# A change to a kernel

A Trainium2 kernel in Tile. Each change is traced through the code before it is run; then its result is given, and at the end why.

## The inputs

From the reference program:

~~~python
kernel_name = 'mk_metaformer_d2_conv_nchw256_4e482f'
~~~

The reference program's inputs, by name, type and shape:

~~~text
x: float32 [4, 256, 64, 64]
L0_conv_w_off: float32 [27, 256, 3, 3]
L0_conv_b_off: float32 [27]
L0_conv_w_conv: float32 [256, 256, 3, 3]
L0_ffn_U_i: float32 [256, 256]
L0_ffn_V_i: float32 [256, 256]
L0_ffn_b_i: float32 [256]
L0_ffn_U_f: float32 [256, 256]
L0_ffn_V_f: float32 [256, 256]
L0_ffn_b_f: float32 [256]
L0_ffn_U_c: float32 [256, 256]
L0_ffn_V_c: float32 [256, 256]
L0_ffn_b_c: float32 [256]
L0_ffn_U_o: float32 [256, 256]
L0_ffn_V_o: float32 [256, 256]
L0_ffn_b_o: float32 [256]
L1_conv_w: float32 [256, 3]
L1_conv_gamma: float32 [256]
L1_conv_beta: float32 [256]
L1_conv_running_mean: float32 [256]
L1_conv_running_var: float32 [256]
L1_ffn_U_i: float32 [256, 256]
L1_ffn_V_i: float32 [256, 256]
L1_ffn_b_i: float32 [256]
L1_ffn_U_f: float32 [256, 256]
L1_ffn_V_f: float32 [256, 256]
L1_ffn_b_f: float32 [256]
L1_ffn_U_c: float32 [256, 256]
L1_ffn_V_c: float32 [256, 256]
L1_ffn_b_c: float32 [256]
L1_ffn_U_o: float32 [256, 256]
L1_ffn_V_o: float32 [256, 256]
L1_ffn_b_o: float32 [256]
~~~

## The kernel

This version passes the check below. Parts that the changes do not touch are left out, as marked.

~~~python
from contextlib import ExitStack
import numpy as np
import concourse.bass as bass
import concourse.tile as tile
from concourse import bass_isa, mybir
from concourse._compat import with_exitstack
from concourse.bass import ds
from concourse.masks import make_identity
F32 = mybir.dt.float32
I32 = mybir.dt.int32
AF = mybir.ActivationFunctionType
ALU = mybir.AluOpType
AX = mybir.AxisListType
PSUM = bass.MemoryType.PSUM
DRAM = bass.MemoryType.DRAM
P = 128
B, C, H, W = 4, 256, 64, 64
T = H * W
NC = C // P
K = 9
NOM = 27
R = H // 2
NTILE = 2 * W
OC = 8
NB = 8
RING = 40
TX, TY = W + 3, H + 4
NENT = TX * TY
WARM = 16
FIRST = 2
# ... lines 31 to 35 left out
    for _ in range(3):
# ... lines 37 to 42 left out
    st = pool.tile([P, n, 6], F32, name="st", tag=f"st{n}")
# ... lines 44 to 49 left out
def norm_of(nc, pool, st, eps, out=None):
    n = st.shape[1]
    s = pool.tile([P, n], F32, name="lns", tag=f"lns{n}")
    d = pool.tile([P, n], F32, name="lnd", tag=f"lnd{n}")
    v = pool.tile([P, n], F32, name="lnv", tag=f"lnv{n}")
    low = pool.tile([P, n], F32, name="low", tag=f"low{n}")
    nc.vector.tensor_sub(d, st[:, :, 1], st[:, :, 4])
    nc.vector.tensor_add(v, st[:, :, 2], st[:, :, 5])
    nc.vector.tensor_mul(d, d, d)
    nc.vector.tensor_add(s, st[:, :, 1], st[:, :, 4])
    nc.vector.scalar_tensor_tensor(v, d, C / 4.0, v, ALU.mult, ALU.add)
    nc.vector.tensor_scalar(v, v, 1.0 / C, eps, ALU.mult, ALU.add)
    rs = inv_sqrt(nc, pool, v, n)
    nc.vector.scalar_tensor_tensor(low, s, -0.5, rs, ALU.mult, ALU.mult)
    if out is not None:
        nc.vector.tensor_scalar(out[0], s, 0.5, None, ALU.mult)
        nc.vector.tensor_copy(out[1], rs)
    return rs, low
def normalize(nc, out, x, rs, low, j, f=AF.Identity):
    nc.scalar.activation(out, x, f, scale=rs[:, j : j + 1], bias=low[:, j : j + 1])
def prepare(tc, pools, const, wts_, x_in, table):
    after = pools["after"]
# ... lines 72 to 74 left out
    stp, gp, vp, ps_tr, ps_ac, ps_ms, sm, cm_p = (
        pools[n] for n in ("chunk", "square", "v", "tr", "acc", "misc", "small", "cm")
    )
    ring = pools["ring"].rearrange("p n c -> p (n c)")
    tabs = table.rearrange("(i x y) c -> i x y c", i=B, y=TY)
    gr = sm.tile([P, 2, OC, 2 * K], F32, name="gr", tag="gr", bufs=1)
    first = sm.tile([P, 1], F32, name="first", tag="first", bufs=1)
# ... lines 82 to 95 left out
    def turned(even, odd):
        pt = ps_ms.tile([P, 2, NC, P], F32, name="pt", tag=("ms", "ys")[len(count) % 2])
        count.append(0)
        for e, x in enumerate((even, odd)):
            for k in range(NC):
                nc.tensor.transpose(pt[:, e, k], x[:, k * P : (k + 1) * P], ident)
        xt = cm_p.tile([P, 2, NC, P], F32, name="xc", tag="cm")
        nc.scalar.copy(xt, pt)
        return xt
# ... lines 105 to 130 left out
        last = {t[0]: i for i, t in enumerate(todo)}
        done = [o for o in last if (o + 1) * OC < c0 + n or (o + 1) * OC == W == c0 + n]
        for i, (o, e, p, q, pick, es, kx, ky) in enumerate(todo):
# ... lines 134 to 153 left out
    def samples(o, om):
# ... lines 155 to 168 left out
        over = whole.bitcast(F32)
# ... lines 170 to 187 left out
    def keep(o, w):
        for e in range(2):
            nc.sync.dma_start(plan[e * (W // OC) + o], w[:, e])
    def to_table(t0, e, x):
        n = x.shape[1]
        for i in range(B):
            rows = tabs[i, :, 2 + e : 2 + H : 2].rearrange("x y c -> y x c")
            own = x[i * R : (i + 1) * R]
            both = bass.AP(own.tensor, own.offset, [own.ap[0], [C, n - 1], [1, 2 * C]])
# ... lines 197 to 205 left out
    N = len(groups)
    tiles_of, norms = {}, {}
# ... lines 208 to 213 left out
    def stats(g):
        if g < N:
            xs, n = tiles_of[g], groups[g][3]
            rs, low = row_stats(nc, sm, xs, 1e-6)
            norms[g] = [(x[:, j], rs, low, e * n + j) for j in range(n) for e, x in enumerate(xs)]
    def norm(g, n):
        for x, rs, low, j in norms[g][:n]:
            normalize(nc, x, x, rs, low, j)
        del norms[g][:n]
# ... lines 223 to 231 left out
    xt = turned(*(x[:, 0] for x in tiles_of[0]))
    summed, sampled, ready = None, [], []
    for g, (lo, hi, c, n) in enumerate(groups):
# ... lines 235 to 237 left out
        for j in range(n):
# ... lines 239 to 242 left out
            if nxt is not None:
                xt = turned(*(x[:, (j + 1) % n] for x in nxt))
# ... lines 245 to 247 left out
        summed = (c, z, lo, hi)
# ... lines 249 to 255 left out
        ready = []
# ... lines 257 to 262 left out
class InOrder:
    def __init__(self, tc):
        self.tc, self.last = tc, {}
    def __call__(self, ins):
        i = ins.ins
        if i.engine in self.last:
            self.tc.add_manual_dep(
                i,
                self.last[i.engine],
                mybir.DependencyInfo(mybir.DependencyClass.NoSync, mybir.DependencyReason.DATA),
                reason="in order",
            )
        self.last[i.engine] = i.name
class Ordered:
    class Engine:
        def __init__(self, engine, after):
            self.engine, self.after = engine, after
        def __getattr__(self, name):
            op = getattr(self.engine, name)
            def told(*args, **kw):
                ins = op(*args, **kw)
                self.after(ins)
                return ins
            return told
    def __init__(self, nc, after):
        self.nc = nc
        for e in ("tensor", "vector", "scalar", "gpsimd", "sync"):
            setattr(self, e, Ordered.Engine(getattr(nc, e), after))
    def __getattr__(self, name):
        return getattr(self.nc, name)
def lstm_weights(nc, pool, U, V, bias, tag="", late=lambda ins: None):
    Us = pool.tile([P, NC, 3, C], F32, name=f"Us{tag}")
    Vs = pool.tile([P, NC, 3, C], F32, name=f"Vs{tag}")
# ... lines 296 to 302 left out
GATES = (2, 0, 1)
SHARED = ((2, 0), (1,))
def project(nc, G, Us, x, shared=SHARED):
# ... lines 306 to 328 left out
def recur(nc, G, Vs, h, shared=SHARED):
    for gs in shared:
        for g in gs:
            for m in range(NC):
                for k in range(NC):
                    nc.tensor.matmul(
                        G[g][:, m],
                        Vs[:, k, g, m * P : (m + 1) * P],
                        h[:, k],
                        start=False,
                        stop=(g == gs[-1] and m == NC - 1 and k == NC - 1),
                        skip_group_check=True,
                    )
def update(nc, pool, shape, G, bs, h, cell, out):
    tg = pool.tile(shape, F32, name="tg", tag="tg")
    ti = pool.tile(shape, F32, name="ti", tag="ti")
    to = pool.tile(shape, F32, name="to", tag="to")
    hc = pool.tile(shape, F32, name="hc", tag="hc")
    th = pool.tile(shape, F32, name="th", tag="th")
    nc.vector.tensor_mul(hc, h, cell)
    for t, g, f in ((tg, 2, AF.Tanh), (ti, 0, AF.Sigmoid)):
        for m in range(NC):
            nc.scalar.activation(t[:, m], G[g][:, m], f, bias=bs[:, g, m : m + 1])
    nc.vector.tensor_mul(tg, tg, ti)
    nc.vector.tensor_add(cell, hc, tg)
    for m in range(NC):
        nc.scalar.activation(to[:, m], G[1][:, m], AF.Sigmoid, bias=bs[:, 1, m : m + 1])
    nc.scalar.activation(th, cell, AF.Tanh)
    nc.vector.tensor_mul(out, to, th)
def segments(x):
    return x.rearrange("p k (i r) -> p k i r", i=B)
ORDER = [*range(NTILE - WARM, NTILE), *range(NTILE)]
def shift(nc, to, guess):
    to, guess = segments(to), segments(guess)
    nc.vector.memset(to[:, :, :, 0:1], 0.0)
    nc.vector.tensor_copy(to[:, :, :, 1:R], guess[:, :, :, 0 : R - 1])
class Spare:
    def __init__(self):
# ... lines 367 to 378 stand in the diff
            else:
                n += 1
    def empty(self):
        return not any(self.todo.values())
def sample_and_recur(tc, pools, const, wconv, x_in, table, plan, x1, x2, weights, cnt, gate):
    nc = Ordered(tc.nc, pools["after"])
    ident = const[0]
    Us, Vs, bs = weights
    stp, gp, vp, ps_tr, ps_ac, ps_ms, ps_a, ps_b, sm, st, cm_p, yp = (
        pools[n] for n in ("chunk", "square", "v", "tr", "acc", "misc", "ga", "gb", "small", "state", "cm", "y")
    )
    ring = pools["ring"]
    shape = [P, NC, P]
    spare = Spare()
    give = spare.give
    PAIRS = NTILE * K // 2
    STEPS = len(ORDER)
    AHEAD = 5
    def place(n, k=1):
        return ring[:, n % RING : n % RING + k]
    chunk = {}
    def plan_of(c):
        if c not in chunk:
            chunk[c] = stp.tile([P, 5, OC, K], F32, name=f"used{c}", tag="used", bufs=3)
# ... lines 403 to 413 left out
            sq = gp.tile([P, 4 * C], F32, name="square", tag="square")
# ... lines 415 to 423 left out
    def scale(n):
# ... lines 425 to 434 left out
    def turn(n):
        r = rounds[n]
        r["tr"] = ps_tr.tile([P, 2, NC, P], F32, name="tr", tag="tr")
        for i in range(2):
            for k in range(NC):
                nc.tensor.transpose(r["tr"][:, i, k], r["v"][i][:, k * P : (k + 1) * P], ident)
# ... lines 441 to 462 left out
    through = set(range(FIRST))
    def fetch(p):
        n = 2 * p
        if n < NTILE:
            assert n < RING or {n - RING, n - RING + 1} <= through
            nc.sync.dma_start(place(n, 2), x_in[:, ORDER[n] : ORDER[n] + 2])
        elif n % NB == 0:
            assert {*range(n - RING, n - RING + NB)} <= through
            nc.sync.dma_start(place(n, NB), x1[:, ORDER[n] : ORDER[n] + NB])
    sts = {}
    def stat(b):
        if b not in sts:
            sts[b] = [
                sm.tile([P, 2 * NB], F32, name=n, tag=f"{n}b", bufs=4) for n in ("su", "nm", "ss")
            ]
        return sts[b]
    def plus(x, a, b, j):
        su = stat(b)[0]
        nc.vector.scalar_tensor_tensor(x, x, 1.0, a, ALU.mult, ALU.add, accum_out=su[:, j : j + 1])
    def spread(n, k, b, j, slot):
        su, nm, ss = stat(b)
        nc.scalar.activation(nm[:, j : j + k], su[:, j : j + k], AF.Copy, scale=-1.0 / C)
        for i in range(k):
            c = slice(j + i, j + i + 1)
            sq = sm.tile([P, C], F32, name="sq", tag="sqb", bufs=1)
# ... lines 488 to 495 stand in the diff
        b, j = divmod(2 * p, NB)
        for i in range(2):
            plus(x[:, i], a[:, i], b, j + i)
        nc.sync.dma_start(x1[:, ORDER[2 * p] : ORDER[2 * p] + 2], x)
        give("ACT", slot + 1, 1.5, lambda s: spread(2 * p, 2, b, j, s))
    eps = sm.tile([P, 2 * NB], F32, name="epsb", tag="epsb", bufs=1)
    nc.vector.memset(eps[:, 0:NB], 1e-5)
    nc.vector.memset(eps[:, NB:], 1e-6)
    normal = {}
    def norms(b, lo, hi, slot):
        _, nm, ss = stat(b)
        d, v, rs, low = (
            sm.tile([P, 2 * NB], F32, name=n, tag=f"{n}b{b}" if n in keep else f"{n}b", bufs=1 if n in keep else 3)[
                :, lo:hi
            ]
            for keep in (("rs", "low") if b < WARM // NB else (),)
            for n in ("d", "v", "rs", "low")
        )
        def newton():
            nc.vector.tensor_mul(d, rs, rs)
            nc.vector.scalar_tensor_tensor(d, d, -0.5, v, ALU.mult, ALU.mult)
            nc.vector.scalar_tensor_tensor(rs, d, 1.5, rs, ALU.add, ALU.mult)
        def first(slot):
            nc.vector.scalar_tensor_tensor(v, ss[:, lo:hi], 1.0 / C, eps[:, lo:hi], ALU.mult, ALU.add)
            nc.vector.tensor_scalar(
                rs.bitcast(I32), v.bitcast(I32), -0.5, float(0x5F3759DF), ALU.mult, ALU.add
            )
            newton()
            give("DVE", slot, 0.9, second)
        def second(slot):
            newton()
            newton()
            give("DVE", slot, 0.4, last)
        def last(slot):
            nc.vector.tensor_mul(low, nm[:, lo:hi], rs)
            if b < WARM // NB:
                normal[b] = rs, low
            if lo < NB:
# ... lines 534 to 545 stand in the diff
        return lambda: taken[tag] < n
    def normed(b, p, rs, low, slot):
        taken["xn"] += 1
        xn = yp.tile([P, 2, C], F32, name="xn", tag="xn")
        n = b * NB + 2 * p
        for i in range(2):
            normalize(nc, xn[:, i], place(n + i)[:, 0], rs, low, 2 * p + i)
        if n < WARM:
            through.update((n, n + 1))
        give("PE", slot + 1, 0.44, lambda s: turned(n, xn, s), room("ms", 1))
    def turned(n, xn, slot):
        taken["ms"] += 1
        pt = ps_ms.tile([P, 2, NC, P], F32, name="xt", tag="ms")
        for i in range(2):
            for k in range(NC):
                nc.tensor.transpose(pt[:, i, k], xn[:, i, k * P : (k + 1) * P], ident)
        taken["xn"] -= 1
        give("ACT", slot + 1, 0.6, lambda s: kept(n, pt), room("cm", 6))
    cms = {}
    def kept(n, pt):
        taken["cm"] += 1
        cms[n] = cm_p.tile([P, 2, NC, P], F32, name="cm", tag="cm")
        nc.scalar.copy(cms[n], pt)
        taken["ms"] -= 1
    def styled(b, p, slot):
# ... lines 571 to 589 stand in the diff
    pending = []
    def lanes(y):
        nc.vector.tensor_add(gate.lanes, gate.lanes, y)
        pending.pop()
    ys = []
    def summed(y, last, slot):
        assert not pending
        for x in (gate.lanes, y) if not ys else (y,):
            if not ys:
                ys.append(ps_ms.tile([B, 2, C], F32, name="ys", tag="ys"))
            for i in range(2):
                for q in range(2):
                    nc.tensor.matmul(
                        ys[0][:, q],
                        gate.own,
                        x[:, q, i],
                        start=(x is gate.lanes and i + q == 0),
                        stop=(last and i + q == 2),
                        skip_group_check=True,
                    )
        if last:
            give("DVE", slot + 1, 0.6, lambda s: nc.vector.tensor_copy(gate.sum, ys[0]))
    def step_slot(n):
        return START + (9 * n) // 2
    START = 52
    state = {}
    def begin():
        state["cell"] = st.tile(shape, F32, name="cell", tag="cell")
        state["cguess"] = st.tile(shape, F32, name="cguess", tag="cguess")
        state["hguess"] = st.tile(shape, F32, name="hguess", tag="hguess")
        state["h"] = st.tile(shape, F32, name="h", tag="h", bufs=3)
        state["hc"] = st.tile(shape, F32, name="hc", tag="hc")
# ... lines 622 to 624 left out
    G = {}
    def project_part(n, gs):
# ... lines 627 to 630 left out
        else:
            G[n][gs[0]] = ps_b.tile([P, NC, P], F32, name="gb", tag="gb")
# ... lines 633 to 636 left out
    def gates_of(n, gs):
        for g, f in gs:
            name = {2: "tg", 0: "ti", 1: "to"}[g]
            state[name] = st.tile(shape, F32, name=name, tag=name)
            for m in range(NC):
                nc.scalar.activation(state[name][:, m], G[n][g][:, m], f, bias=bs[:, g, m : m + 1])
    def added(n, slot):
        h = state.pop(("h", n))
        taken["ms"] += 1
        ht = ps_ms.tile([P, C], F32, name="ht", tag="ms")
        for k in range(NC):
            nc.tensor.transpose(ht[:, k * P : (k + 1) * P], h[:, k], ident)
        def add(slot):
            b, j = divmod(n, NB)
            plus(place(n)[:, 0], ht, b + 2, NB + j)
            taken["ms"] -= 1
            if j == NB - 1:
                t0 = ORDER[n] - NB + 1
                nc.sync.dma_start(x2[:, t0 : t0 + NB], place(b * NB, NB))
            give("ACT", slot + 1, 0.9, lambda s: spread(n, 1, b + 2, NB + j, s))
        give("DVE", slot + 1, 0.48, add)
    def core(s, engine):
        us = 0.0
        for n in sorted({max(0, (2 * (s - START - d)) // 9 + e) for d in range(5) for e in (0, 1)}):
            if not FIRST <= n < STEPS:
                continue
            at = s - step_slot(n)
            if engine == "PE":
# ... lines 665 to 674 stand in the diff
                    project_part(n + 1, SHARED[at - 2])
                    us += 1.8 if at == 2 else 0.9
                if at == 3 and n >= WARM:
                    give("PE", s, 0.22, lambda slot, n=n: added(n, slot), room("ms", 1))
            if engine == "ACT":
                if at == 1:
                    gates_of(n, ((2, AF.Tanh), (0, AF.Sigmoid)))
                    us += 1.0
                if at == 2:
                    gates_of(n, ((1, AF.Sigmoid),))
                    state["th"] = st.tile(shape, F32, name="th", tag="th")
                    nc.scalar.activation(state["th"], state["c"], AF.Tanh)
                    us += 0.9
            if engine == "DVE":
                if at == 1:
                    nc.vector.tensor_mul(state["tg"], state["tg"], state["ti"])
                    nc.vector.tensor_add(state["c"], state["hc"], state["tg"])
                    us += 0.86
                if at == 2:
                    h = state["hguess"] if n == WARM - 1 else st.tile(shape, F32, name="h", tag="h", bufs=3)
                    nc.vector.tensor_mul(h, state["to"], state["th"])
                    if n >= WARM:
                        state["h", n] = h
                    if n == WARM - 1:
                        h = st.tile(shape, F32, name="h", tag="h", bufs=3)
                        shift(nc, h, state["hguess"])
                        shift(nc, state["cell"], state["cguess"])
                        state["c"] = state["cell"]
                    state["h"] = h
                    if n + 1 < STEPS:
                        state["hc"] = st.tile(shape, F32, name="hc", tag="hc")
# ... lines 706 to 711 stand in the diff
    for n in range(AHEAD):
        gather(n)
# ... lines 714 to 720 stand in the diff
            if p >= NTILE // 2:
                b, q = divmod(2 * p, NB)
                give(
                    "ACT",
                    s + 12,
                    0.9,
                    lambda slot, b=b, q=q // 2: normed(b, q, *normal[b - NTILE // NB], slot),
                    room("xn", 2),
                )
        if 0 <= s - 2 < PAIRS:
            copy(s - 2)
# ... lines 732 to 752 stand in the diff
        nc.vector.tensor_sub(d, end, guess)
        nc.vector.tensor_mul(d, d, d)
        ok = st.tile([P, NC, P], F32, name="ok", tag="th")
        nc.vector.tensor_scalar(
            segments(ok)[:, :, :, 0 : R - 1],
            segments(d)[:, :, :, 0 : R - 1],
            TOL * TOL,
            None,
            ALU.is_le,
            ALU.add,
# ... lines 763 to 769 stand in the diff
    st, cm_p, sm, ps_ms, yp = (pools[n] for n in ("state", "cm", "small", "misc", "y"))
    shape = [P, NC, P]
    ring = pools["ring"][:, 0 : 3 * NB].rearrange("p (b j) c -> p b j c", b=3)
    N, NBATCH = len(ORDER), len(ORDER) // NB
    def load(b):
# ... lines 775 to 805 stand in the diff
            xn = turned.pop((b, p))
            pt = ps_ms.tile([P, 2, NC, P], F32, name="xt", tag="ys")
            for i in range(2):
                for k in range(NC):
                    nc.tensor.transpose(pt[:, i, k], xn[:, i, k * P : (k + 1) * P], ident)
            turned[b, p] = pt
    def keep(b, p):
        if b < NBATCH:
            cms[b, p] = cm_p.tile([P, 2, NC, P], F32, name="cm", tag="cm")
            nc.scalar.copy(cms[b, p], turned.pop((b, p)))
    banks = {}
    def project_half(n, half):
# ... lines 818 to 820 left out
        if half == 0:
            one = ("ga", "gb")[n // 2 % 2]
            banks[n] = {
                g: pools[at].tile([P, NC, 2, P], F32, name=f"g{at}", tag=at)
                for g, at in zip(GATES, ("acc", "tr", one))
            }
        project_two(nc, banks[n], Us, cms[b, p], half)
        if half == 1:
            del cms[b, p]
    def gates_at(n):
        return {g: bank[:, :, n % 2] for g, bank in banks[n - n % 2].items()}
# ... lines 832 to 854 stand in the diff
            nc.tensor.transpose(ht[:, k * P : (k + 1) * P], out[:, k], ident)
        nc.vector.tensor_add(ring[:, b % 3, j], ring[:, b % 3, j], ht)
    def spare(b, j):
        if b == 0:
            for t in {2: (0, 1, 2), 3: (3, 4, 5), 4: (6, 7)}.get(j, ()):
                gated(1, t)
            if j == 4:
                norms(1)
            if j >= 4:
                norm(1, j - 4)
            if j > 4:
                turn(1, j - 5)
                keep(1, j - 5)
            for t in {5: (0, 1), 6: (2, 3, 4), 7: (5, 6, 7)}.get(j, ()):
                gated(2, t)
            return
        if (b, j) == (1, 0):
            turn(1, 3)
            keep(1, 3)
        if j == 0:
            norms(b + 1)
        if 1 <= j <= 4:
            norm(b + 1, j - 1)
        if 2 <= j <= 5:
            turn(b + 1, j - 2)
            keep(b + 1, j - 2)
        for t in {2: (0, 1), 3: (2,), 4: (3,), 5: (4,), 6: (5,), 7: (6, 7)}.get(j, ()):
            gated(b + 2, t)
# ... lines 883 to 889 stand in the diff
            for m in range(NC):
                nc.scalar.activation(t[:, m], G[g][:, m], f, bias=bs[:, g, m : m + 1])
        nc.vector.tensor_mul(tg, tg, ti)
        nc.vector.tensor_add(c, hc, tg)
        nc.scalar.activation(th, c, AF.Tanh)
        nc.vector.tensor_mul(out, to, th)
        h = out
        if n == WARM - 1:
            h = st.tile(shape, F32, name="h", tag="h", bufs=3)
            shift(nc, h, hguess)
            shift(nc, cell, cguess)
            c = cell
# ... lines 902 to 910 stand in the diff
        if j == NB - 1 and b < 2:
            load(b + 3)
# ... lines 913 to 920 stand in the diff
        kp = pools["keep"]
        nc = tc.nc
        self.low = kp.tile([P, NTILE], F32, name="glow", tag="glow")
        self.rs = kp.tile([P, NTILE], F32, name="grs", tag="grs")
        self.mx = kp.tile([P, 2, C], F32, name="gmx", tag="gmx")
        nc.vector.memset(self.mx, -3.0e38)
        self.lanes = kp.tile([P, 2, 2, C], F32, name="lanes", tag="lanes")
        nc.vector.memset(self.lanes, 0.0)
        self.sum = self.lanes[:B, :, 0]
# ... lines 930 to 940 stand in the diff
        NU = NC * 3
        BIG = 3.0e38
        def each(v, n):
            return v.unsqueeze(1).to_broadcast([P, B, n])
        u = wk.tile([P, B, NC, 3], F32, name="u", tag="u")
        mx = wk.tile([P, C], F32, name="mx", tag="mx")
        nc.vector.tensor_max(mx, self.mx[:, 0], self.mx[:, 1])
        pm = ps_ms.tile([P, NC, P], F32, name="pm", tag="ms")
        for k in range(NC):
            nc.tensor.transpose(pm[:, k], mx[:, k * P : (k + 1) * P], ident)
        nc.vector.tensor_reduce(
            u[:, :, :, 1].rearrange("p i k -> p k i"), pm.rearrange("p k (i r) -> p k i r", i=B), AX.X, ALU.max
        )
        pq = ps_ms.tile([P, 2, NC, B], F32, name="pq", tag="ys")
# ... lines 955 to 958 left out
        nc.vector.tensor_scalar(me, pq[:, 0].rearrange("p k i -> p i k"), 1.0 / T, None, ALU.mult)
        va = wk.tile([P, B * NC], F32, name="va", tag="va")
        va3 = va.rearrange("p (i k) -> p i k", i=B)
        nc.vector.scalar_tensor_tensor(va3, me, float(T), me, ALU.mult, ALU.mult)
        nc.vector.tensor_sub(va3, pq[:, 1].rearrange("p k i -> p i k"), va3)
        nc.vector.tensor_scalar(va, va, 1.0 / (T - 1.0), 1e-30, ALU.mult, ALU.max)
        r = inv_sqrt(nc, sm, va, B * NC)
        nc.vector.tensor_mul(u[:, :, :, 2], va3, r.rearrange("p (i k) -> p i k", i=B))
# ... lines 967 to 988 stand in the diff
        )
        med = wk.tile([P, B], F32, name="med", tag="med")
        nc.vector.tensor_add(med, mid[:, 0], mid[:, 1])
        e = wk.tile([P, B, NU], F32, name="e", tag="e")
        e3 = wk.tile([P, B, NU], F32, name="e3", tag="e3")
        nc.vector.scalar_tensor_tensor(
            e, med.unsqueeze(2).to_broadcast([P, B, NU]), 0.5, uf, ALU.mult, ALU.add
# ... lines 996 to 998 left out
        nc.vector.tensor_mul(e3, e3, each(ws.rearrange("p k s -> p (k s)"), NU))
        z = wk.tile([P, B, NC], F32, name="z", tag="z")
        nc.vector.tensor_reduce(z, e3.rearrange("p i (k s) -> p i k s", k=NC), AX.X, ALU.add)
        nc.vector.tensor_sub(z, z, each(rmean, NC))
        nc.vector.tensor_mul(z, z, each(scale, NC))
        nc.vector.tensor_add(z, z, each(beta, NC))
        gt = wk.tile([P, B, NC], F32, name="gt", tag="gt")
        nc.scalar.activation(gt, z, AF.Sigmoid)
        G2 = wk.tile([P, NC, P], F32, name="G2", tag="G2")
        pg = ps_ms.tile([P, C], F32, name="gp", tag="ms")
        for k in range(NC):
            nc.vector.tensor_copy(
                G2[:, k].rearrange("p (i r) -> p i r", i=B), gt[:, :, k : k + 1].to_broadcast([P, B, R])
            )
            nc.tensor.matmul(pg[:, k * P : (k + 1) * P], G2[:, k], ident, start=True, stop=True)
        gb = self.pools["keep"].tile([P, C], F32, name="gb", tag="gb")
# ... lines 1015 to 1017 left out
    nc.scalar.activation(out, var, AF.Sqrt, bias=eps)
# ... lines 1019 to 1049 left out
def lstm_in_order(tc, X, const, U, V, bias):
    nc = tc.nc
    _, mean_w, _, eps5 = const
    shape = [P, NC, B]
    with ExitStack() as ctx:
        wp = ctx.enter_context(tc.tile_pool(name="ow", bufs=1))
        wk = ctx.enter_context(tc.tile_pool(name="ok", bufs=2))
        st = ctx.enter_context(tc.tile_pool(name="os", bufs=3))
        ps_g = ctx.enter_context(tc.tile_pool(name="op_g", bufs=1, space=PSUM))
        ps_s = ctx.enter_context(tc.tile_pool(name="op_s", bufs=2, space=PSUM))
        Us, Vs, bs = lstm_weights(nc, wp, U, V, bias)
        hist = wp.tile([P, NC, B, W + 1], F32, name="hist")
        cell = wp.tile(shape, F32, name="ocell")
# ... lines 1063 to 1065 left out
        with tc.For_i(0, H, 1) as i:
# ... lines 1067 to 1079 left out
            G = [ps_g.tile([P, NC, B, W], F32, name=f"oG{g}") for g in range(3)]
# ... lines 1081 to 1088 left out
def channel_gate(tc, X, const, w, gamma, beta, mean, var):
    nc = tc.nc
    _, mean_w, eps6, eps5 = const
    NB = 512
    NU = NC * 3
    BIG = 3.0e38
    with ExitStack() as ctx:
        wp = ctx.enter_context(tc.tile_pool(name="gw", bufs=1))
        dram = ctx.enter_context(tc.tile_pool(name="gd", bufs=2, space=DRAM))
        yp = ctx.enter_context(tc.tile_pool(name="gy", bufs=1))
        wk = ctx.enter_context(tc.tile_pool(name="gk", bufs=2))
        ps = ctx.enter_context(tc.tile_pool(name="gp", bufs=4, space=PSUM))
# ... lines 1101 to 1107 left out
        scale = wp.tile([P, NC], F32, name="scale")
        rstd(nc, scale, vec["rvar"], eps5)
        nc.vector.tensor_mul(scale, scale, vec["gamma"])
        for b in range(B):
# ... lines 1112 to 1135 left out
            ud = dram.tile([P, NU], F32, name="ud", tag="ud")
            uf = u.rearrange("p k s -> p (k s)")
            nc.sync.dma_start(ud, uf)
            ub = wk.tile([P, P * NU], F32, name="ub", tag="ub")
            nc.sync.dma_start(ub, ud.rearrange("(a p) s -> a (p s)", a=1).to_broadcast([P, P * NU]))
            lt = wk.tile([P, NU], F32, name="lt", tag="lt")
            le = wk.tile([P, NU], F32, name="le", tag="le")
# ... lines 1143 to 1146 left out
            pick = wk.tile([P, 2], F32, name="pick", tag="pick")
            for i, place in enumerate((P * NU // 2 - 1, P * NU // 2)):
                here = wk.tile([P, NU], F32, name="here", tag="here")
# ... lines 1150 to 1171 left out
            gate = wk.tile([P, NC], F32, name="gate", tag="gate")
# ... lines 1173 to 1176 left out
def in_order(tc, x1, out, ffn, gate):
    nc = tc.nc
    with ExitStack() as ctx:
        cp = ctx.enter_context(tc.tile_pool(name="oc", bufs=1))
        X = cp.tile([P, NC, B, T], F32, name="X")
# ... lines 1182 to 1189 left out
        const = (ident, mean_w, eps6, eps5)
# ... lines 1191 to 1194 left out
        with ExitStack() as ctx2:
            tp = ctx2.enter_context(tc.tile_pool(name="oin", bufs=2))
            ps = ctx2.enter_context(tc.tile_pool(name="oin_p", bufs=2, space=PSUM))
            for t, cols in each_tile():
                a = tp.tile([P, C], F32, name="a", tag="a")
                nc.sync.dma_start(a, x1[:, t])
                pt = ps.tile([P, NC, P], F32, name="opt", tag="opt")
# ... lines 1202 to 1208 left out
        with ExitStack() as ctx2:
            tp = ctx2.enter_context(tc.tile_pool(name="oout", bufs=2))
            ps = ctx2.enter_context(tc.tile_pool(name="oout_p", bufs=2, space=PSUM))
            for t, cols in each_tile():
# ... lines 1213 to 1215 left out
                pt = ps.tile([P, C], F32, name="opt", tag="opt")
# ... lines 1217 to 1222 left out
def metaformer_kernel(ctx: ExitStack, tc: tile.TileContext, a: dict, out: bass.AP):
    nc = tc.nc
    fp = ctx.enter_context(tc.tile_pool(name="flag", bufs=1))
    dr = ctx.enter_context(tc.tile_pool(name="dram", bufs=1, space=DRAM))
    cnt = fp.tile([P, 2, 2], F32, name="cnt")
    x1 = dr.tile([P, NTILE, C], F32, name="x1d")
    x2 = dr.tile([P, NTILE, C], F32, name="x2d")
    ffn = [[[a[f"L{layer}_ffn_{kind}_{g}"] for g in "ioc"] for kind in "UVb"] for layer in range(2)]
    gate = [a[f"L1_conv_{n}"] for n in ("w", "gamma", "beta", "running_mean", "running_var")]
    with ExitStack() as main:
        def pool(name, bufs, space=None):
            kw = {} if space is None else {"space": space}
            return main.enter_context(tc.tile_pool(name=name, bufs=bufs, **kw))
        cp = pool("const", 1)
        pools = {
# ... lines 1238 to 1261 left out
        const = (ident, from_above, from_below)
        pools["ring"] = cp.tile([P, RING, C], F32, name="ring")
        pools["numbers"] = lambda table: table.rearrange("e (c a) -> (e c) a", a=1)
        pools["after"] = InOrder(tc)
# ... lines 1266 to 1270 left out
        nc.sync.dma_start(
            brow, a["b_off"].rearrange("(a b o) -> a b o", a=1, b=1).to_broadcast([1, 2 * OC, NOM])
# ... lines 1273 to 1276 left out
        plan = prepare(tc, pools, const, (woff, ones, brow, wconv, w_conv, (a["grid"], a["first"])), a["x"], table)
        weights = [lstm_weights(nc, cp, *ffn[n], tag=n, late=pools["after"]) for n in range(2)]
        ws = cp.tile([P, NC, 3], F32, name="ws")
        nc.sync.dma_start(ws, gate[0].rearrange("(k p) u -> p k u", p=P))
        vec = []
        for name, v in zip(("gamma", "beta", "rmean", "rvar"), gate[1:]):
            t = cp.tile([P, NC], F32, name=name)
            with nc.allow_non_contiguous_dma(reason="256 numbers"):
                nc.sync.dma_start(t, v.rearrange("(k p) -> p k", p=P))
            vec.append(t)
        gamma, beta, rmean, rvar = vec
        nc.vector.tensor_scalar(rvar, rvar, 1e-5, None, ALU.add)
# ... lines 1289 to 1298 stand in the diff
    all_held = 4.0 * NC * B * (R - 1)
    nc.vector.tensor_scalar(bad, held, all_held - 0.5, None, ALU.is_lt)
    anybad = fp.tile([P, 1], F32, name="anybad")
    nc.gpsimd.partition_all_reduce(anybad, bad, P, bass_isa.ReduceOp.max)
    flag = fp.tile([P, 1], I32, name="flag")
    nc.vector.tensor_copy(flag, anybad)
    again = nc.values_load(flag[0:1, 0:1], min_val=0, max_val=1)
    with tc.If(again > 0):
        in_order(tc, x1, out, ffn, gate)
def sampling_grid():
# ... lines 1309 to 1312 left out
    first = (np.repeat(np.arange(B), R)[:, None] * NENT + 2 * TY + 2) * 2 * C
    return grid.reshape(P, 2, OC, 2 * K), first.astype(np.float32)
# ... lines 1315 to 1343 left out
~~~

## The check

Each version is built for the chip and then run in the instruction-level simulator with its race detector on. The run must end, and the outputs must be finite and agree with the reference within bounds. A version can fail by a data race, a semaphore race, a deadlock, NaN or inf, wrong values, a read of memory that it has not written, or a refusal by the build. The simulator fills memory that was never written with NaN and refuses most reads of bytes that still belong to an earlier tile. Tile gives a tile its slot at its first write; tiles of one tag take their slots in the order in which the code first writes them, while other ready work may be reordered; a deadlock over slots is found when the kernel is built. The race detector takes semaphore waits and drains, with what follows from them, as order. Queue order serves between TensorE's matmuls and transposes, except in the row-tile case below; on another engine it does not order a compute instruction's write after an earlier compute instruction's read, whatever the distance. It also counts as data races, when nothing orders them, two engines on one PSUM bank and 32-partition quadrant, reads included; two matmuls from different row tiles of one tiling mode into one bank and quadrant; and two Pool instructions in which different Q7 cores both read or both write the same 16 partitions, the cores being counted from each operand's start partition. A wait on an engine's compute instruction covers its earlier compute instructions. Most reads of SBUF or PSUM bytes last written under another tensor's name are refused, padding included.

## Change 1, to the kernel above

~~~diff
--- before.py
+++ after.py
@@ -367,12 +367,12 @@
         self.todo = {}
     def give(self, engine, slot, us, do, room=lambda: True):
         self.todo.setdefault(engine, []).append((slot, us, do, room))
-    def run(self, engine, slot, us):
+    def run(self, engine, slot, us, late=6):
         left = self.todo.get(engine, [])
         n = 0
         while n < len(left):
             ready, cost, do, room = left[n]
-            if ready <= slot and room() and (cost <= us + 0.3 or slot - ready > 6):
+            if ready <= slot and room() and (cost <= us + 0.3 or slot - ready > late):
                 del left[n]
                 us -= cost
                 do(slot)
@@ -488,8 +488,10 @@
             nc.scalar.activation(sq, place(n + i)[:, 0], AF.Square, bias=nm[:, c], accum_out=ss[:, c])
         have[b] = have.get(b, 0) + k
         lo, hi = 0 if b < NTILE // NB else NB, 2 * NB if b >= 4 else NB
-        if have[b] == hi - lo:
-            norms(b, lo, hi, slot + 1)
+        parts = (lo, hi - 2, hi) if b == STEPS // NB + 1 else (lo, hi)
+        for lo, hi in zip(parts, parts[1:]):
+            if have[b] == hi - parts[0]:
+                norms(b, lo, hi, slot + 1)
     have = {}
     def sampled(p, slot):
         x, a = place(2 * p, 2), acc.pop(p)
@@ -534,12 +536,18 @@
                 for p in range(FIRST // 2 if b == 0 else 0, NB // 2):
                     give("ACT", slot + 1 + 7 * p, 0.9, lambda s, p=p: normed(b, p, rs, low, s), room("xn", 2))
             if hi > NB:
-                y0 = NB - lo
-                at = slice(ORDER[(b - 2) * NB], ORDER[(b - 2) * NB] + hi - NB)
-                nc.vector.tensor_copy(gate.rs[:, at], rs[:, y0:])
-                nc.vector.tensor_copy(gate.low[:, at], low[:, y0:])
-                for p in range((hi - NB) // 2):
-                    give("ACT", slot + 2 + 3 * p, 1.7, lambda s, p=p: styled(b - 2, p, s), room("y", 2))
+                first = max(lo - NB, 0)
+                at = slice(ORDER[(b - 2) * NB] + first, ORDER[(b - 2) * NB] + hi - NB)
+                nc.vector.tensor_copy(gate.rs[:, at], rs[:, NB + first - lo :])
+                nc.vector.tensor_copy(gate.low[:, at], low[:, NB + first - lo :])
+                for p in range(first // 2, (hi - NB) // 2):
+                    give(
+                        "ACT",
+                        slot + 2 + 3 * (p - first // 2),
+                        1.15,
+                        lambda s, p=p: styled(b - 2, p, s),
+                        room("y", 2),
+                    )
         give("DVE", slot, 0.9, first)
     taken = {"xn": 0, "y": 0, "ms": 0, "ys": 0, "cm": 0}
     def room(tag, n):
@@ -571,19 +579,22 @@
         taken["y"] += 1
         n = b * NB + 2 * p
         y = yp.tile([P, 2, 2, C], F32, name="y", tag="y")
-        for i in range(2):
+        def one(i):
             t = ORDER[n + i]
             for q, f in enumerate((AF.Identity, AF.Square)):
                 normalize(nc, y[:, q, i], place(n + i)[:, 0], gate.rs, gate.low, t, f)
-        through.update((n, n + 1))
-        if slot < PAIRS - 8:
-            pending.append(y)
-            give("DVE", slot + 1, 1.25, lambda s: lanes(y))
-            give("DVE", slot + 2, 0.75, lambda s: highest(y, 1))
-        else:
-            last = b == STEPS // NB - 1 and p == NB // 2 - 1
-            give("PE", slot + 1, 1.88, lambda s: summed(y, last, s))
-            give("DVE", slot + 1, 0.75, lambda s: highest(y, 1))
+        def other(slot):
+            one(1)
+            through.update((n, n + 1))
+            if n + 4 < STEPS:
+                pending.append(y)
+                give("DVE", slot + 1, 1.25, lambda s: lanes(y))
+                give("DVE", slot + 2, 0.75, lambda s: highest(y, 1))
+            else:
+                give("PE", slot + 1, 1.88, lambda s: summed(y, n + 2 == STEPS, s))
+                give("DVE", slot + 1, 0.75, lambda s: highest(y, 1))
+        one(0)
+        give("ACT", slot, 1.15, other)
     def highest(y, used):
         nc.vector.tensor_max(gate.mx, gate.mx, y[:, 0])
         taken["y"] -= used
@@ -665,10 +676,10 @@
                 if n == FIRST and at in (-2, -1):
                     project_part(FIRST, SHARED[at + 2])
                     us += 1.8 if at == -2 else 0.9
-                if at == 0:
+                if at == 0 and n > FIRST:
                     recur(nc, G[n], Vs, state["h"], (SHARED[0],))
                     us += 1.8
-                if at == 1:
+                if at == 1 and n > FIRST:
                     recur(nc, G[n], Vs, state["h"], (SHARED[1],))
                     us += 0.9
                 if at in (2, 3) and n + 1 < STEPS:
@@ -706,6 +717,16 @@
                         nc.vector.tensor_mul(state["hc"], h, state["c"])
                     us += 0.86
         return us
+    BESIDE = {"ACT": 1.7, "DVE": 1.1, "PE": 1.9}
+    ALONE = {"ACT": (0.3, -1, 1.6, 1.2, 0.3), "DVE": (0.5, -1, 1.3, 1.0, 0.5), "PE": (-1, -1, -1, 2.0, -1)}
+    def fill(engine, s, us):
+        if s < PAIRS + 4:
+            spare.run(engine, s, BESIDE[engine] - us)
+        elif s < PAIRS + 16 or s > step_slot(STEPS - 1) + 3:
+            spare.run(engine, s, 9.0)
+        else:
+            n = (2 * (s - START)) // 9
+            spare.run(engine, s, ALONE[engine][s - step_slot(n if step_slot(n) <= s else n - 1)], 1000)
     begin()
     for p in range(2):
         fetch(p)
@@ -714,7 +735,6 @@
     scale(0)
     s = 0
     while s <= step_slot(STEPS) or not spare.empty():
-        over = s >= PAIRS + 4
         if s % 9 == 0 and s // 9 + 2 <= STEPS // 2 - 1:
             p = s // 9 + 2
             fetch(p)
@@ -732,21 +752,19 @@
         us = core(s, "ACT")
         if s + 1 < PAIRS:
             scale(s + 1)
-        spare.run("ACT", s, (9.0 if over else 1.7) - us)
+        fill("ACT", s, us)
         if s < PAIRS:
             combine(s)
-        us = core(s, "DVE")
-        spare.run("DVE", s, (9.0 if over else 1.1) - us)
+        fill("DVE", s, core(s, "DVE"))
         if 0 <= s - 3 < PAIRS:
             convolve(s - 3, s)
-        us = core(s, "PE")
-        spare.run("PE", s, (9.0 if over else 1.9) - us)
+        fill("PE", s, core(s, "PE"))
         if 0 <= s - 1 < PAIRS:
             turn(s - 1)
         if s + AHEAD < PAIRS:
             gather(s + AHEAD)
         s += 1
-    count_held(nc, st, cnt, ((state["h"], state["hguess"]), (state["cell"], state["cguess"])))
+    return lambda: count_held(nc, st, cnt, ((state["cell"], state["cguess"]), (state["h"], state["hguess"])))
 def count_held(nc, st, cnt, pairs):
     for i, (end, guess) in enumerate(pairs):
         d = st.tile([P, NC, P], F32, name="dif", tag="hc")
@@ -763,7 +781,7 @@
             accum_out=cnt[:, i : i + 1],
         )
 def gated_lstm(tc, pools, const, weights, src, dst, cnt, gate):
-    nc = Ordered(tc.nc, InOrder(tc))
+    nc = Ordered(tc.nc, pools["after"])
     ident = const[0]
     Us, Vs, bs = weights
     rs_y, low_y, gb = gate
@@ -775,31 +793,36 @@
         if b < NBATCH:
             t0 = ORDER[b * NB]
             nc.sync.dma_start(ring[:, b % 3], src[:, t0 : t0 + NB])
-    def store(b):
+    def store(b, lo=0, hi=NB):
         t0 = ORDER[b * NB]
-        nc.sync.dma_start(dst[:, t0 : t0 + NB], ring[:, b % 3])
+        nc.sync.dma_start(dst[:, t0 + lo : t0 + hi], ring[:, b % 3, lo:hi])
     sts, normal, turned, cms = {}, {}, {}, {}
     def gated(b, j):
         if b >= NBATCH:
             return
         t, x = ORDER[b * NB] + j, ring[:, b % 3, j]
-        if b not in sts:
-            n = NB - FIRST if b == 0 else NB
-            sts[b] = sm.tile([P, n, 6], F32, name="st", tag=f"st{n}")
+        lo, hi = part(b, j)
+        if j == lo:
+            sts[b, lo] = sm.tile([P, hi - lo, 6], F32, name="st", tag=f"st{hi - lo}")
         d = yp.tile([P, C], F32, name="d", tag="y")
         normalize(nc, d, x, rs_y, low_y, t)
         nc.vector.tensor_mul(d, d, gb)
         nc.vector.tensor_add(x, x, d)
-        nc.vector.bn_stats(sts[b][:, j - FIRST if b == 0 else j], x)
-    def norms(b):
+        nc.vector.bn_stats(sts[b, lo][:, j - lo], x)
+    def part(b, j):
+        if b > 0:
+            return 0, NB
+        return (FIRST, FIRST + 2) if j < FIRST + 2 else (FIRST + 2, NB)
+    def norms(b, lo=0):
         if b < NBATCH:
-            normal[b] = norm_of(nc, sm, sts.pop(b), 1e-5)
+            normal[b, lo] = norm_of(nc, sm, sts.pop((b, lo)), 1e-5)
     def norm(b, p):
         if b < NBATCH:
             xn = yp.tile([P, 2, C], F32, name="xn", tag="xn")
             for i in range(2):
                 j = 2 * p + i
-                normalize(nc, xn[:, i], ring[:, b % 3, j], *normal[b], j - FIRST if b == 0 else j)
+                lo, _ = part(b, j)
+                normalize(nc, xn[:, i], ring[:, b % 3, j], *normal[b, lo], j - lo)
             turned[b, p] = xn
     def turn(b, p):
         if b < NBATCH:
@@ -832,23 +855,25 @@
     cell = st.tile(shape, F32, name="cell", tag="cell")
     cguess = st.tile(shape, F32, name="cguess", tag="cguess")
     hguess = st.tile(shape, F32, name="hguess", tag="hguess")
-    h = st.tile(shape, F32, name="h", tag="h", bufs=3)
     hc = st.tile(shape, F32, name="hc", tag="hc")
-    nc.vector.memset(h, 0.0)
-    nc.vector.memset(cguess, 0.0)
-    nc.vector.memset(hc, 0.0)
+    nc.gpsimd.memset(cguess, 0.0)
+    nc.gpsimd.memset(hc, 0.0)
     for b in range(3):
         load(b)
-    for j in range(FIRST, NB):
+    def ready(b, p):
+        norm(b, p)
+        turn(b, p)
+        keep(b, p)
+    c, last = cguess, None
+    for j in range(FIRST, FIRST + 2):
         gated(0, j)
-    norms(0)
-    for p in range(FIRST // 2, NB // 2):
-        norm(0, p)
-        turn(0, p)
-        keep(0, p)
-    c, last = cguess, None
+    norms(0, FIRST)
+    ready(0, FIRST // 2)
     for half in range(2):
         project_half(FIRST, half)
+    for j in range(FIRST + 2, NB):
+        gated(0, j)
+    norms(0, FIRST + 2)
     def put(b, j, out):
         ht = ps_ms.tile([P, C], F32, name="ht", tag="ms")
         for k in range(NC):
@@ -883,7 +908,8 @@
     for n in range(FIRST, N):
         b, j = divmod(n, NB)
         G = gates_at(n)
-        recur(nc, G, Vs, h, [(g,) for g in GATES])
+        if n > FIRST:
+            recur(nc, G, Vs, h, [(g,) for g in GATES])
         tg, ti, to, th = (st.tile(shape, F32, name=t, tag=t) for t in ("tg", "ti", "to", "th"))
         out = hguess if n == WARM - 1 else st.tile(shape, F32, name="h", tag="h", bufs=3)
         for t, g, f in ((tg, 2, AF.Tanh), (ti, 0, AF.Sigmoid), (to, 1, AF.Sigmoid)):
@@ -902,9 +928,14 @@
         if n + 1 < N:
             hc = st.tile(shape, F32, name="hc", tag="hc")
             nc.vector.tensor_mul(hc, h, c)
+        if n == FIRST:
+            for p in range(FIRST // 2 + 1, NB // 2):
+                ready(0, p)
         project_half(n - n % 2 + 2, n % 2)
         if last is not None:
             put(*last)
+            if last[:2] == (NBATCH - 1, NB // 2 - 1):
+                store(last[0], 0, NB // 2)
             if last[1] == NB - 1:
                 store(last[0])
                 load(last[0] + 3)
@@ -913,8 +944,8 @@
         last = (b, j, out) if n >= WARM else None
         spare(b, j)
     put(*last)
-    store(last[0])
-    count_held(nc, st, cnt, ((h, hguess), (cell, cguess)))
+    store(last[0], NB // 2, NB)
+    count_held(nc, st, cnt, ((cell, cguess), (h, hguess)))
 class Gate:
     def __init__(self, tc, pools, const, params):
         self.tc, self.pools, self.const, self.params = tc, pools, const, params
@@ -930,11 +961,8 @@
         self.own = kp.tile([P, B], F32, name="own", tag="own")
         ident = const[0]
         nc.vector.tensor_reduce(self.own, ident.rearrange("p (i r) -> p i r", i=B), AX.X, ALU.add)
-    def finish(self):
-        with self.tc.high_priority():
-            return self.gates()
-    def gates(self):
-        nc = self.tc.nc
+    def gates(self, meanwhile):
+        nc = Ordered(self.tc.nc, self.pools["after"])
         ident = self.const[0]
         sm, ps_ms, wk, gp = (self.pools[n] for n in ("small", "misc", "median", "square"))
         ws, scale, rmean, beta = self.params
@@ -967,22 +995,38 @@
         uf = u.rearrange("p i k s -> p i (k s)")
         ud = self.pools["dram"].tile([B, P * NU], F32, name="ud", tag="ud")
         nc.sync.dma_start(ud.rearrange("i (p s) -> p i s", s=NU), uf)
+        ubs = []
+        for i in range(B):
+            ubs.append(gp.tile([P, P * NU], F32, name="ub", tag="square"))
+            nc.sync.dma_start(ubs[i], ud[i : i + 1].to_broadcast([P, P * NU]))
+        OWN = 4
+        minus = wk.tile([P, B, NU - OWN], F32, name="minus", tag="minus")
+        nc.scalar.activation(minus, uf[:, :, OWN:], AF.Copy, scale=-1.0)
+        meanwhile()
         le = wk.tile([P, B, NU], F32, name="le", tag="le")
+        net = wk.tile([P, B, NU - OWN], F32, name="net", tag="net")
+        both = wk.tile([P, B, NU - OWN], F32, name="both", tag="both")
         cmp = gp.tile([P, P * NU], F32, name="cmp", tag="square")
-        for i in range(B):
-            ub = gp.tile([P, P * NU], F32, name="ub", tag="square")
-            nc.sync.dma_start(ub, ud[i : i + 1].to_broadcast([P, P * NU]))
-            for j in range(NU):
+        for i, ub in enumerate(ubs):
+            for j in range(OWN):
                 nc.vector.tensor_scalar(
                     cmp, ub, uf[:, i, j : j + 1], None, ALU.is_le, ALU.add, accum_out=le[:, i, j : j + 1]
                 )
+            for j in range(NU - OWN):
+                sg = gp.tile([P, P * NU], F32, name="sg", tag="square")
+                c = slice(j, j + 1)
+                nc.scalar.activation(sg, ub, AF.Sign, bias=minus[:, i, c], accum_out=net[:, i, c])
+                nc.scalar.activation(sg, sg, AF.Square, accum_out=both[:, i, c])
+        nc.vector.tensor_add(net, net, both)
+        nc.vector.tensor_scalar(le[:, :, OWN:], net, -0.5, float(P * NU), ALU.mult, ALU.add)
         pick = wk.tile([P, 2, B], F32, name="pick", tag="pick")
+        here = wk.tile([P, 2, B, NU], F32, name="here", tag="here")
         for n, place in enumerate((P * NU // 2 - 1, P * NU // 2)):
-            here = wk.tile([P, B, NU], F32, name="here", tag="here")
-            nc.vector.tensor_scalar(here, le, float(place), None, ALU.is_gt)
-            nc.vector.tensor_scalar(here, here, 1.0, BIG, ALU.subtract, ALU.mult)
-            nc.vector.tensor_sub(here, here, uf)
-            nc.vector.tensor_reduce(pick[:, n], here, AX.X, ALU.max)
+            nc.vector.tensor_scalar(here[:, n], le, float(place), BIG, ALU.is_le, ALU.mult)
+        nc.vector.scalar_tensor_tensor(
+            here, here, -1.0, uf.unsqueeze(1).to_broadcast([P, 2, B, NU]), ALU.mult, ALU.subtract
+        )
+        nc.vector.tensor_reduce(pick, here, AX.X, ALU.max)
         mid = wk.tile([P, 2, B], F32, name="mid", tag="mid")
         nc.gpsimd.partition_all_reduce(
             mid.rearrange("p n i -> p (n i)"), pick.rearrange("p n i -> p (n i)"), P, bass_isa.ReduceOp.max
@@ -1289,10 +1333,10 @@
         scale = cp.tile([P, NC], F32, name="scale")
         nc.vector.tensor_mul(scale, gamma, inv_sqrt(nc, pools["small"], rvar, NC))
         gt = Gate(tc, pools, const, (ws, scale, rmean, beta))
-        sample_and_recur(
+        held = sample_and_recur(
             tc, pools, const, wconv, a["x"], table, plan, x1, x2, weights[0], cnt[:, 0], gt
         )
-        gated_lstm(tc, pools, const, weights[1], x2, out, cnt[:, 1], gt.finish())
+        gated_lstm(tc, pools, const, weights[1], x2, out, cnt[:, 1], gt.gates(held))
     held = fp.tile([P, 1], F32, name="held")
     nc.vector.tensor_reduce(held, cnt.rearrange("p l i -> p (l i)"), AX.X, ALU.add)
     bad = fp.tile([P, 1], F32, name="bad")
~~~

### Trace

1. The hunks in order.
- `Spare.run` takes `late`.
- `spread` splits the norms of batch 19 into columns 8:14 and 14:16; `last` copies `gate.rs`/`gate.low` by parts and gives `styled` at 1.15.
- `styled` becomes two ScalarE halves; lanes or PE sums are chosen by `n + 4 < STEPS`.
- `core` skips `recur` at n == FIRST.
- `fill`, `BESIDE` and `ALONE` replace the `over` budgets.
- `count_held` is deferred into `gates`.
- `gated_lstm` uses the shared order, splits batch 0 statistics (tags st2, st4), drops the zero `h`, uses Pool memsets and stores the last batch in halves.
- `Gate.gates` is ordered, holds four `ub` tiles of tag "square", and counts two of six columns with Sign and Square on ScalarE.

2. Is the split of batch 19 exact? STEPS // NB + 1 = 19, parts = (8, 14, 16). `have` = 6 calls norms(19, 8, 14); `have` = 8 calls norms(19, 14, 16). In the second, first = 6, `at` covers two columns, `rs[:, 8 + 6 - 14 :]` is the whole slice of two, and p runs over 3 only. The shapes agree.

3. Is the Sign count right? net = #gt − #lt, both = #gt + #lt, the sum is 2·#gt, and −0.5·sum + 768 = #le. The bias `minus[:, i, c]` is written by the Copy activation before use. `here` becomes −uf, or −BIG − uf, as before. This closes. How many "square" slots there are is in left-out lines: four `ub`, one `cmp` and one `sg` make six if all are live together. Not decided here. What `partition_all_reduce` returns to `Ordered` is not printed either.

4. Does `gated_lstm` find every name? part(0, 2) = (2, 4) and part(0, 4) = (4, 8); norm(0, 2) uses normal[0, 4] at columns 0 and 1. ready(0, 2) and ready(0, 3) come at n = 2 before `project_half(4, 0)` takes cms[0, 2]. `h` is assigned at n = 2 before `recur` of n = 3. The names hold.

5. Can the index into ALONE leave its range? START = 52, PAIRS = 576, so ALONE holds from s = 592 to 698. s = 592: n = 120, index 0. s = 596: d = 544, 1088 // 9 = 120, index 4. s = 597: n = 121, index 1. s = 698: n = 143, index 3. Even steps have indices 0..4, odd steps 1..4. In range, and index 3 occurs exactly once per step.

6. What may PE run then? `"PE": (-1, -1, -1, 2.0, -1)` with late 1000: at −1 the test `cost <= us + 0.3` fails for every cost, and `slot - ready > 1000` never holds. PE has one opportunity per step, at index 3. Costs 0.44, 0.22 and 1.88 all fit 2.3, so no item is too large by itself.

7. Does `room` allow two items in that opportunity? `added` is given with `room("ms", 1)`, and `turned` too. Each does `taken["ms"] += 1` on running. The release is in `add` (DVE) or `kept` (ACT), which run in later fills. Therefore at most one of {`added`, `turned`} runs per step, whatever the budget.

8. What is the demand? `if at == 3 and n >= WARM` gives one `added` every step, which already fills the single place. `turned` comes on top: the loop gives `normed` for p ≥ 64 at s = 9(p − 2), ready at s + 12 = 9p − 6. For p = 67..71 that is 597, 606, 615, 624, 633, all inside ALONE. These five `turned` must run there, since their cms are needed by `project_part` at step_slot(2p − 1) + 2 = 652 to 688. Each puts `added` one step further behind, and nothing recovers it before 699.

9. By hand, for the loop's pairs alone and taking `normed` at the first fitting ACT slot (index 2):
- step 121 (s = 599): of these, the list is [t67, a121]; t67 runs. `kept` (0.6) passes at index 4, budget 0.3 + 0.3.
- step 122: a121. Step 123: a122, with [t68, a123] left. Step 124: t68, leaving a123 and a124.
- steps 125, 126: a123, a124. Step 127 (s = 626): t69; pending a125, a126, a127.
- steps 128, 129: a125, a126. Step 130 (s = 640): t70; pending a127, a128, a129, a130, with t71 queued.

If backlog on ACT delays `normed`, the same growth comes later; t70 must still precede 679, or `cms` lacks its key.

10. What does a pending `added` hold? `state["h", n] = h`, with h from `st.tile(shape, F32, name="h", tag="h", bufs=3)`, read by the transposes in `added`. On this count, at step 130, index 2, h_130 is to be written while h_127, h_128 and h_129 all wait for `added`. The earliest, a127, is emitted at index 3 of step 131 (s = 644).

11. Can PE reach a127 without h_130? At step 131, indices 0 and 1, PE emits `recur(nc, G[n], Vs, state["h"], ...)`, whose `state["h"]` is h_130. `InOrder` ties each PE instruction to the one before it, so a127's transposes follow that recur. h_130 waits for h_127's slot, the slot waits for a127, a127 waits for recur(131), and recur(131) waits for h_130. The cycle is closed.

12. Could the earlier phase hide it? Before 592 the budget was 9.0 or BESIDE in every slot, so PE had several opportunities per step and `added` and `turned` both fitted. A lag of zero at 592 is thus the best start, and it still grows to four or five. Ordering on other engines cannot free an h tile, because its last reader is the PE transpose.

13. Remaining places. Reading a gate at n = FIRST without `recur` leaves project's partial sum complete in value, since h was zero; the Trainium skill's PSUM page allows a synchronised read in the middle of a group. `assert not pending` is met only for n ≥ 140, with DVE filled before PE. The deferred count reads tiles that nothing reallocates meanwhile.

14. Weighing: the slot cycle on tag "h" around step 130 follows from printed budgets, `room` and bufs=3. The scheduler should find it while building, before anything is simulated. The "square" slots would be a second possible cycle of the same kind. A missing `cms` key from ACT backlog is less likely for the loop's pairs, as there are about 55 slots of margin. The forecast is a deadlock over slots.

Verdict before the run: it deadlocks (chance of passing: 8 in 100).

### Result

The version deadlocked.

~~~text
DeadlockException: Deadlock detected!
Tile h_27715 (needed by I-27716, InstTensorTensor from kernel.py::283) is waiting for a slot of tag 'h' (without tag= or offset=, a tile's tag is its name) of pool 'state' (bufs=3); all of that tag's slots are held by h_27551, h_27603, h_27660.
If the tiles on a line above must be live at the same time, raise bufs= for their tag or give some of them another tag.
  line 1384, in kernel: with tile.TileContext(nc, schedule_with_timeline_sim=True) as tc:
~~~

## Trying a fix

Steps 6 to 11 already found it: `h_27715` is the product that `I-27716` writes, and `h_27551`, `h_27603` and `h_27660` are the three unread ones filling tag 'h', bufs=3. The repair must give PE a second opportunity per step, after DVE's `add` can release `ms`.

~~~diff
--- before.py
+++ after.py
@@ -719,5 +719,5 @@
         return us
     BESIDE = {"ACT": 1.7, "DVE": 1.1, "PE": 1.9}
-    ALONE = {"ACT": (0.3, -1, 1.6, 1.2, 0.3), "DVE": (0.5, -1, 1.3, 1.0, 0.5), "PE": (-1, -1, -1, 2.0, -1)}
+    ALONE = {"ACT": (0.3, -1, 1.6, 1.2, 0.3), "DVE": (0.5, -1, 1.3, 1.0, 0.5), "PE": (-1, -1, -1, 2.0, 0.5)}
     def fill(engine, s, us):
         if s < PAIRS + 4:
~~~

Index 4 follows index 3 in every step, and there DVE's 0.5 admits `add` at 0.48 before PE is filled, so two steps offer four places for two `added` and one `turned`. The 0.5 admits those but not `summed`. A `highest` taken first, or `kept` waiting for `cm`, can still hold `ms`, though probably within the three h tiles. The unprinted count of "square" slots is the main further risk, since six tiles may be needed. Chance of passing: 62 in 100.

The patched version was refused by the build.

~~~text
AssertionError: 
  line 726, in fill: spare.run(engine, s, 9.0)
  line 378, in run: do(slot)
  line 594, in <lambda>: give("PE", slot + 1, 1.88, lambda s: summed(y, n + 2 == STEPS, s))
  line 607, in summed: assert not pending
~~~

### A second try, on top of the first

The build now stops in Python, before slots are checked again, so the run does not settle the first fault; another shows. The 9.0 branch, after s = 698, ran `summed` with `pending` filled. Change 1 splits batch 19 but gives each part's `styled` from its own slot. If part one ends at S, n = 136, 138 and 140 are ready at S+2, S+5 and S+8. With PE behind, part two likely ends at S+2, making n = 142 ready at S+4. Its `summed` is ready at S+5, when `other` for 138 has just filled `pending` and `lanes` waits for S+6. Besides the assert, `last` would precede n = 140. The repair must keep the last two pairs in order and hold `summed` until `lanes` has run.

~~~diff
--- before.py
+++ after.py
@@ -547,5 +547,5 @@
                         1.15,
                         lambda s, p=p: styled(b - 2, p, s),
-                        room("y", 2),
+                        lambda n=(b - 2) * NB + 2 * p: taken["y"] < 2 and (n + 4 < STEPS or n - 1 in through),
                     )
         give("DVE", slot, 0.9, first)
@@ -592,5 +592,5 @@
                 give("DVE", slot + 2, 0.75, lambda s: highest(y, 1))
             else:
-                give("PE", slot + 1, 1.88, lambda s: summed(y, n + 2 == STEPS, s))
+                give("PE", slot + 1, 1.88, lambda s: summed(y, n + 2 == STEPS, s), lambda: not pending)
                 give("DVE", slot + 1, 0.75, lambda s: highest(y, 1))
         one(0)
~~~

For n = 140 and 142 the `through` test demands the pair before, so `summed` is queued in order and `last` comes last; `not pending` lets it run only after `lanes`, which waits on no room, so neither wait can close a circle. The assertion stays as it was. The patch leaves earlier pairs alone. Remaining risks are whether index 4 really frees the h tiles in time, and the unprinted count of "square" slots, where six tiles may be wanted. Chance of passing: 64 in 100.

The patched version passed the check.

The run confirms both patches together, not the second's timing: "With PE behind" remains a guess. "Unread" is false: `recur` reads each h; the transposes in `added` wait. "Must" is too strong: other room or slots might serve. The patch cures both faults, giving up PE's empty index 4 and an early last `styled`. At DVE index 4 `highest` (0.75) may still pass `lanes` (1.25). It was not run on a chip.

## Why change 1 failed

Two rules decide the case, both from the code.

A tile that waits for its tag's slots is lost when all of them are held and every reader that would free one stands, in an ordered engine's queue, behind a reader of the waiting tile. The shared "ms" place stood in the passing kernel too; there the budget of 9.0 let PE take spare work in every slot from 580.

Work queued with separate ready slots is sure to run in the order of need only if something states that order. Before the change one `norms` call served all of batch 19, so its four `styled` had ready slots three apart and the last pair came last. The split gave the last pair a start of its own, and only the timing kept it behind. Filling DVE before PE does not help when `lanes` becomes ready one slot after `summed`. The `through` test and `not pending` now state the order, and the patched version passes with the assertion still in place.

On a chip. The build stops while the instructions are being ordered, so no program exists and nothing reaches a chip.

The trace in hindsight. Steps 6 to 11 decided the first fault, and the message confirms its tag and its holders. It does not confirm step 130, which counts only the loop's pairs and rests on ACT taking `normed` at its first fitting slot, as step 9 allowed, and on `kept` finding room in "cm". Step 13 was too quick with `assert not pending`: filling DVE before PE serves only if `other` for n = 138 has run in an earlier slot than the `summed` it precedes, and step 2, which checked the shapes of the split, did not ask in which order the two parts become due. The failing version happened to satisfy the assertion, since it reached the scheduler; the first try moved the timing. The doubts of step 3, the "square" slots and what `partition_all_reduce` returns, rested on code that is not printed; the patched version keeps that code and passes, so both are harmless to this check. The second cycle named in step 14 is not met there.

To carry over. When a change cuts the slots in which queued work may run, count the items due per step against the opportunities and the shared `room` places. Then check whether the backlog holds all of a tag's `bufs` slots while an ordered engine must first issue a reader of the next tile. Where a change splits a queue's source in two, check that any order the parts need is stated and does not rest on their timing.
